# A change to a kernel

A Trainium2 kernel in raw Bass. Each change is traced through the code before it is run; then its result is given, and at the end why.

## The inputs

From the reference program:

~~~python
kernel_name = 'mk_seq_postln_d2_jaxref_r8_804cb2'
~~~

The reference program's inputs, by name, type and shape:

~~~text
L0_attn_x: float32 [2, 1024, 256]
L0_attn_w_qkv: float32 [256, 768]
L0_attn_w_out: float32 [256, 256]
L0_attn_b_out: float32 [256]
L0_ffn_W_up: float32 [1024, 256]
L0_ffn_W_gate: float32 [1024, 256]
L0_ffn_W_down: float32 [256, 1024]
L1_attn_Wq: float32 [256, 256]
L1_attn_Wkv: float32 [256, 128]
L1_attn_Wo: float32 [256, 256]
L1_attn_bo: float32 [256]
L1_ffn_w_gate: float32 [1024, 256]
L1_ffn_w_up: float32 [1024, 256]
L1_ffn_w_down: float32 [256, 1024]
~~~

## The kernel

This version passes the check below. Parts that the changes do not touch are left out, as marked.

~~~python
from contextlib import ExitStack
import numpy as np
import concourse.bass as bass
from concourse import mybir
ALU = mybir.AluOpType
ACT = mybir.ActivationFunctionType
AX = mybir.AxisListType
F32 = mybir.dt.float32
F32R = mybir.dt.float32r
BF16 = mybir.dt.bfloat16
I32 = mybir.dt.int32
P = 128
B, T, D = 2, 1024, 256
TOK = B * T
NT = TOK // P
TB = T // P
KD = D // P
H, HD = 16, 16
HG = 4
NG = H // HG
N = B * NG
E = 1024
KE = E // P
CH = 512
NC = TOK // CH
RING = 4
CT = CH // P
WIN, GLOB = 32, 64
PARTS = 3
Q_PART = (0, 0, 0, 1, 1, 2)
K_PART = (0, 1, 2, 0, 1, 0)
NPAIR = len(Q_PART)
# ... lines 33 to 36 left out
QUANT_EPS = 1e-8
# ... lines 38 to 46 left out
        self.index = index
        self.dot_rows = NPAIR * HD
        self.score_rows = self.dot_rows + (0 if index == 0 else NPOS)
        self.rows = self.score_rows + 2
# ... lines 51 to 64 left out
    lo, hi = half * CH, (half + 1) * CH
# ... lines 66 to 69 left out
def selected(layer, half, kt):
    lo, hi = columns_of(layer, half, kt)
    if layer.index == 0:
        return (kt * P, kt * P + P) if lo <= kt * P < hi else None
    j0 = key_tile(layer, kt)[0]
    a, b = max(lo, j0 - WIN), min(hi, j0 + P + WIN)
    return (a, b) if a < b else None
def plan(layer, group):
# ... lines 78 to 83 left out
    late, last = group >= 1, group == N - 1
    steps, given, given_next = [], 0, 0
    tail = [("values", nq - 1), ("evict", 1), ("norm", 1)]
    for n, (half, kt) in enumerate(quads):
# ... lines 88 to 107 left out
        if n >= 1:
            steps.append(("values", n - 1, 0))
            if quads[n - 1][0] != half:
                steps.append(("evict", quads[n - 1][0], 0))
        if n >= 2 and quads[n - 2][0] != quads[n - 1][0]:
# ... lines 113 to 120 stand in the diff
    return steps
def opening_of(layer, proj):
# ... lines 123 to 144 stand in the diff
        out.append(step)
        if step[0] == "values" and step[2] == 0:
# ... lines 147 to 153 stand in the diff
        self.nc, self.K, self.L, self.dram, self.i = nc, K, L, dram, i
        self.x_loaded = [sem(f"x_loaded{c}") for c in range(NC)] if i == 0 else None
        self.ident_loaded = sem("ident_loaded") if i == 0 else None
        self.w_loaded = sem("wqkv_loaded" + tag)
        self.ffn_loaded = sem("ffn_loaded0") if i == 0 else None
        self.xt_full = sem("xt_full" + tag)
        self.xt_act = sem("xt_act" + tag)
        self.xt_dve = sem("xt_dve" + tag)
        self.proj_full = sem("proj_full" + tag)
# ... lines 163 to 169 stand in the diff
        self.vt_done = sem("vt_done" + tag) if i == 1 else None
        self.cw_step = sem("cw_step") if i == 1 else None
        self.xc_ready = sem("xc_ready") if i == 1 else None
        self.ones_set = sem("ones_set") if i == 0 else None
        self.abs_sum = sem("abs_sum") if i == 0 else None
        self.total = sem("abs_total") if i == 0 else None
        self.tern = sem("ternary_step") if i == 0 else None
        self.width = NW = 3 * D if i == 0 else D + 2 * L.kv_width
        self.xt = prob[:].rearrange("p q h c -> p (q h c)").rearrange("p (k t) -> p k t", k=KD)
        self.part = [buf[:, BUFS - 1, :, :].rearrange("p h t -> p (h t)")[:, j * PARTS * CH:(j + 1) * PARTS * CH]
                     .rearrange("p (k c) -> p k c", k=PARTS) for buf in (K.qop, K.kop) for j in range(RING // 2)]
        self.rest = K.staging[:].rearrange("p (r c) -> p r c", r=RING)
        if i == 0:
            self.w = sb(stack, "wqkv", [P, KD, NW], F32)
# ... lines 184 to 190 stand in the diff
            self.xct, self.xc, self.vt, self.w = (t[:] for t in before_weights)
            self.cw = sb(stack, "cw", [P, 4, NT], F32)
            self.units = [(b, m, c) for b in range(B) for m in (KD, 0, 1) for c in range(2)]
            self.v_units = list(range(B))
        self.turns = [(c, s, k) for c in range(NC) for s in range(1 + i) for k in range(KD)]
# ... lines 196 to 198 left out
    def rows_of(self, m):
        return P if self.i == 0 or self.is_q(m) else self.L.kv_width
# ... lines 201 to 204 left out
    def steps(self, b):
        half, turned = len(self.units) // 2, len(self.turns) // 2
        units = [("unit", u) for u in range(b * half, (b + 1) * half)]
        turns = [("turn", n) for n in range(b * turned, (b + 1) * turned)]
        if self.i == 0:
# ... lines 210 to 226 stand in the diff
            pe.wait_ge(self.rest1, k + 1)
# ... lines 228 to 241 stand in the diff
        if i == 0 or self.is_q(m):
            g0 = b * NG + (m % KD) * (NG // KD)
            dst = (self.dram.q_parts if self.is_q(m) else self.dram.k_parts)[i][:, g0:g0 + NG // KD]
            dst = dst.rearrange("k g d (h t) -> (g d h) k t", t=T)[:, :, cols]
            sp.dma_start(dst, part[u % RING][0:r, :, :]).then_inc(self.sent[u % RING], 16)
        else:
            dst = self.dram.k_parts[i][:, b * NG:(b + 1) * NG].rearrange("k g d t -> (g d) k t")[:, :, cols]
            sp.dma_start(dst, part[u % RING][0:r, :, :]).then_inc(self.sent[u % RING], 16)
    def wait_sent(self, sp, u):
        for k in range(RING):
            sp.wait_ge(self.sent[k], 16 * self.sent_before(u, k))
    def act(self, act, what, k):
        nc, ps = self.nc, self.K.ps
        if what == "divide":
            act.wait_ge(self.cw_step, 4 * k + 1)
            nc.scalar.activation(self.cw[:, 1, CT * k:CT * k + CT], self.cw[:, 0, CT * k:CT * k + CT], ACT.Exp,
# ... lines 258 to 264 stand in the diff
                               ).then_inc(self.xt_act, 1)
        elif what == "v":
            act.wait_ge(self.v_full, k + 1)
            src = ps[:, self.bank("v", k), :]
            if self.i == 0:
                b, c = self.v_units[k]
                for j in range(2):
                    nc.scalar.copy(self.K.v_all[:, b * NG:(b + 1) * NG, 2 * c + j, :],
                                   src[:, j * D:(j + 1) * D].rearrange("p (g d) -> p g d", g=NG)
                                   ).then_inc(self.v_done, 1)
# ... lines 275 to 277 left out
        elif what == "unit":
            b, m, c = self.units[k]
            r = self.rows_of(m)
            src = ps[:, self.bank("unit", k), :]
            act.wait_ge(self.proj_full, k + 1)
            if k >= RING:
                act.wait_ge(self.sent[k % RING], 16 * self.sent_before(k, k % RING))
            nc.scalar.activation(self.part[k % RING][0:r, 0, :], src[0:r, :], ACT.Copy,
                                 scale=0.25 if self.is_q(m) else 1.0).then_inc(self.part1, 1)
            if self.i == 1 and not self.is_q(m):
                nc.scalar.copy(self.vt[r:P, b, c * CH:(c + 1) * CH], src[r:P, :]).then_inc(self.vt_done, 1)
                if c == 0:
                    nc.scalar.copy(self.vt[r:P, b, T:T + GLOB], src[r:P, 0:GLOB]).then_inc(self.vt_done, 1)
            if k >= 1:
# ... lines 292 to 297 stand in the diff
        self.nc.scalar.copy(self.part[u % RING][0:r, 1, :], self.rest[0:r, u % RING, :]).then_inc(self.part2, 1)
    def third_part(self, dve, u):
# ... lines 300 to 306 stand in the diff
            nc.vector.tensor_reduce(self.cw[:, 0, CT * k:CT * k + CT], K.x[:, CT * k:CT * k + CT, :], AX.X, ALU.add,
                                    apply_absolute_value=True).then_inc(self.cw_step, 1)
        elif what == "divide":
            tiles = slice(CT * k, CT * k + CT)
            dve.wait_ge(self.cw_step, 4 * k + 2)
            nc.vector.tensor_scalar(self.cw[:, 2, tiles], self.cw[:, 1, tiles], 1.0, None, ALU.add
                                    ).then_inc(self.cw_step, 1)
            dve.wait_ge(self.cw_step, 4 * k + 3)
# ... lines 315 to 329 stand in the diff
                                      ).then_inc(self.xt_dve, 1)
        elif what == "unit":
            b, m, c = self.units[k]
# ... lines 333 to 365 stand in the diff
        nc, K, ps, i, w = self.nc, self.K, self.K.ps, self.i, self.w
        if what in ("turn", "unit", "v"):
            self.freed(pe, (what, k))
        if what == "turn":
            c, s, half = self.turns[k]
            if i == 0 and half == 0:
                if c == 0:
                    pe.wait_ge(self.ident_loaded, 16)
                pe.wait_ge(self.x_loaded[c], 16)
# ... lines 375 to 381 stand in the diff
            bank = self.bank(what, k)
            if i == 0:
                b, c = self.v_units[k]
                for j in range(2):
                    t0 = b * T + (2 * c + j) * P
                    for half in range(KD):
                        last = nc.tensor.matmul(ps[:, bank, j * D:(j + 1) * D], self.xt[:, half, t0:t0 + P],
                                                w[:, half, 2 * D:3 * D], start=(half == 0), stop=(half == KD - 1))
            else:
                r = self.L.kv_width
                pe.wait_ge(self.vt_done, 3 * (k + 1))
                for t in range(TB):
                    j0 = GLOB + t * P
                    last = nc.tensor.transpose(ps[:, bank, t * HG * HD:(t + 1) * HG * HD],
                                               self.vt[r:P, k, j0:j0 + P], K.ident[r:P, r:P])
            last.then_inc(self.v_full, 1)
        elif what == "unit":
# ... lines 399 to 406 stand in the diff
                last = nc.tensor.matmul(ps[:, self.bank(what, k), :], w[:, half, m * P:(m + 1) * P],
                                        src[:, half, t0:t0 + CH], start=(half == 0), stop=(half == KD - 1))
            last.then_inc(self.proj_full, 1)
# ... lines 410 to 416 stand in the diff
        self.K, self.L, self.dram = K, L, dram
        self.loaded = [sem(f"operands_loaded{tag}{k}") for k in range(BUFS)]
        self.const_rows = [sem(f"constant_rows{tag}{k}") for k in range(2)]
        self.sent = [sem(f"parts_sent{tag}{k}") for k in range(RING)]
        self.loads = 2 * NPAIR + L.index
        self.consts = 1 + L.index
    def constants(self, sp, buf):
        L, kop, kpos = self.L, self.K.kop, self.dram.kpos
        sp.dma_start(kop[L.score_rows:L.rows, buf, :, :],
                     kpos[NPOS - 2:NPOS, 1:2, :].to_broadcast((2, L.key_sets, T))).then_inc(self.const_rows[buf // (BUFS - 1)], 16)
        if L.index == 1:
            sp.dma_start(kop[L.dot_rows:L.score_rows, buf, :, :], kpos).then_inc(self.const_rows[buf // (BUFS - 1)], 16)
# ... lines 429 to 435 stand in the diff
            sp.dma_start(kop[rows, buf, :, :],
                         k.rearrange("d (h t) -> d h t", t=T) if L.index == 0
                         else k.unsqueeze(1).to_broadcast((HD, L.key_sets, T))).then_inc(self.loaded[buf], 16)
        if L.index == 1:
            sp.dma_start(qop[L.dot_rows:L.score_rows, buf, :, :], self.dram.qpos[n]).then_inc(self.loaded[buf], 16)
def attend(nc, sem, sb, K, L, dram, prep):
    i = L.index
    tag = str(i)
    ps, attn, ident, identb, tri, keep = K.ps, K.attn, K.ident, K.identb, K.tri, K.keep
    RD, RS, RA = L.dot_rows, L.score_rows, L.rows
    quads = quads_of(L)
    units = units_of(L)
    NU, NX, NQ = len(units), HG * len(quads), len(quads)
    NM = HG * TB
    last_quad = [max(q for q in range(NQ) if quads[q][0] == half) for half in range(2)]
# ... lines 451 to 457 stand in the diff
    MH = HG if i == 0 else HG // 2
    v_staged = sem("v_staged" + tag)
    residual = prep.residual
    s_full = sem("s_full" + tag)
    max_done = sem("max_done" + tag)
# ... lines 463 to 471 left out
    t_full = sem("t_full" + tag)
    exp_done = sem("exp_done" + tag)
# ... lines 474 to 479 left out
    with ExitStack() as st:
# ... lines 481 to 485 left out
        prob = sb(st, "prob" + tag, [P, 2, HG, CH], F32)
        wf = K.staging
        mpart = sb(st, "mpart" + tag, [P, 2, P // 2], BF16)
        mrow = sb(st, "mrow" + tag, [P, P], BF16)
        ot = sb(st, "ot" + tag, [P, CH], F32)
# ... lines 491 to 496 stand in the diff
        block = st.enter_context(nc.Block())
        @block.sync
        def _(sp):
            def load_table(g):
                sp.dma_start(table[:, g % TABLES, :], dram.table[g % H]).then_inc(table_loaded[g % TABLES], 16)
            def send_rows(n):
                sp.wait_ge(m_copied, n + 1)
# ... lines 504 to 535 left out
            for j in range(3 if i == 1 else 0):
                if j >= 1:
                    sp.wait_ge(w_cut, 4 * j)
                wt = dram.ffn[1][j].rearrange("(k p) n -> p k n", p=P)
                sp.dma_start(wf[:].rearrange("p (k n) -> p k n", k=wt.shape[1]), wt).then_inc(w_loaded, 16)
            for n in range(N - 1):
                if 1 <= n <= N - BUFS:
                    sp.wait_ge(values_done, n * NQ)
                    operands.load(sp, n - 1 + BUFS)
                send_rows(n + 1)
        @block.gpsimd
        def _(pool):
# ... lines 548 to 558 stand in the diff
                for j in range(2):
                    pool.dma_start(K.bias[:, j, :], dram.bias[j].to_broadcast((P, D))).then_inc(K.tri_loaded, 16)
# ... lines 561 to 577 left out
            def step(group, steps):
                for what, k, later in steps:
                    n = group + later
                    if what == "exp" and k % MH == MH - 1 and diagonal[k // HG] is not None:
                        pool.wait_ge(exp_done, n * NX + (k + 1))
                        half, kt = quads[k // HG]
                        a, b = diagonal[k // HG]
                        j0, rows = key_tile(L, kt)
                        cells = prob[0:rows, k // HG % 2, k % HG + 1 - MH:k % HG + 1, a - half * CH:b - half * CH]
                        if i == 0:
                            nc.gpsimd.affine_select(out=cells, in_=cells, pattern=[[0, HG], [1, P]],
                                                    compare_op=ALU.is_ge, fill=zero, base=0, channel_multiplier=-1
                                                    ).then_inc(masked, 1)
                        else:
                            off = a - (j0 - WIN)
                            bits = cells.bitcast(I32)
                            nc.gpsimd.tensor_tensor(bits, bits, keep[0:rows, off:off + b - a].unsqueeze(1)
                                                    .to_broadcast((rows, MH, b - a)), ALU.mult
                                                    ).then_inc(masked, 1)
                    elif what == "stage":
                        if group >= 1:
                            pool.wait_ge(values_done, group * NQ)
                        if n == NG:
                            pool.wait_ge(proj.v_done, (2 - i) * len(proj.v_units))
                        stage(n, n % BUFS)
                    elif what == "cut":
                        j, cols = k // 2, slice(k % 2 * E, (k % 2 + 1) * E)
                        pool.wait_ge(w_loaded, 16 * (j + 1))
                        nc.gpsimd.tensor_copy(K.wffn[:, j, 0, cols], wf[:, cols]).then_inc(w_cut, 1)
                        pool.wait_ge(w_cut, 2 * k + 1)
                        nc.gpsimd.tensor_tensor(K.wffn[:, j, 1, cols], wf[:, cols],
# ... lines 609 to 616 stand in the diff
            for t in range(NT):
                nc.gpsimd.tensor_tensor(K.x[:, t, :], K.x[:, t, :], K.bias[:, i, :], ALU.add).then_inc(residual, 1)
            pool.wait_ge(residual, NT)
            all_groups(step)
        @block.vector
        def _(dve):
            def step(group, steps):
                for what, k, later in steps:
                    n = group + later
                    if what == "max":
                        h, qt, lo, hi = units[k]
# ... lines 628 to 640 left out
                        nc.vector.tensor_tensor_reduce(out=sums[k % 2][:, lo:hi], in0=scores, in1=mask, scale=1.0,
                                                       scalar=LOWEST, op0=ALU.add, op1=ALU.max,
                                                       accum_out=maxes[:, h, qt:qt + 1]).then_inc(max_done, 1)
# ... lines 644 to 659 left out
                    elif what == "norm":
# ... lines 661 to 663 left out
                        side = ps[:, SIDE, :].rearrange("p (a d) -> p a d", d=2 * HD)
# ... lines 665 to 679 left out
        def _(act):
            def step(group, steps):
                for what, k, later in steps:
                    n = group + later
                    if what == "exp":
                        half, kt = quads[k // HG]
                        lo, hi = columns_of(L, half, kt)
                        rows = key_tile(L, kt)[1]
                        q = k // HG
                        if k % HG == 0 and n * NQ + q >= 2:
# ... lines 690 to 696 stand in the diff
                        if k == 1:
                            act.wait_ge(o_turned, n * 2 + 1)
                        nc.scalar.copy(ot[:], ps[:, O_BANK, :]).then_inc(evicted, 1)
                    elif what in Projection.STEPS:
                        proj.act(act, what, k)
                    elif what in Preparation.STEPS:
                        prep.act(act, what, k)
            if i == 0:
                act.dma_start(proj.w[:], dram.wq[0].rearrange("(k p) n -> p k n", p=P)).then_inc(proj.w_loaded, 16)
            else:
                act.dma_start(proj.w[:, :, 0:D], dram.wq[1].rearrange("(k p) n -> p k n", p=P)
                              ).then_inc(proj.w_loaded, 16)
                act.dma_start(proj.w[:, :, D:proj.width], dram.wkv.rearrange("(k p) n -> p k n", p=P)
                              ).then_inc(proj.w_loaded, 16)
# ... lines 711 to 713 left out
        def _(pe):
            def score(k, par):
                h, qt, lo, hi = units[k]
                i0 = qt * P
                for a, b in cut(lo, hi):
                    last = nc.tensor.matmul(ps[:, S_BANK + 2 * (k % S_SLOTS) + a // CH, a % CH:a % CH + b - a],
# ... lines 720 to 733 stand in the diff
                start = True
                for v, a, b in ((1, 0, j0 + WIN), (2, j0 + WIN, j0 + 3 * WIN), (0, j0 + 3 * WIN, T)):
                    a, b = max(a, lo), min(b, hi)
                    if a < b:
                        last = mm(a, b, kop[0:RA, par, v, j0:j0 + rows], q[:, a:b], start)
                        start = False
                return last
            def values(qd, par):
                half, kt = quads[qd]
                lo, hi = columns_of(L, half, kt)
                vt_ = kt if key_tile(L, kt)[1] == P else TB
                opening = qd == 0 or quads[qd - 1][0] != half
# ... lines 746 to 751 left out
                for h in range(HG):
                    last = nc.tensor.matmul(ps[32 * h:32 * h + 32, O_BANK, lo % CH:lo % CH + hi - lo],
# ... lines 754 to 756 left out
                return last
            def step(group, steps):
                for what, k, later in steps:
                    n = group + later
                    b = n % BUFS
# ... lines 762 to 769 stand in the diff
                            pe.wait_ge(loaded[b], (n // BUFS + 1) * (16 * operands.loads))
                        if n * NU + k >= S_SLOTS:
                            pe.wait_ge(max_done, n * NU + (k + 1 - S_SLOTS))
                        score(k, b).then_inc(s_full, 1)
                    elif what == "rows":
# ... lines 775 to 777 left out
                        nc.tensor.transpose(ps[:, SIDE, :].bitcast(BF16)[:, 0:P],
                                            mpart[:].rearrange("p k u -> p (k u)"), identb[:]).then_inc(m_turned, 1)
                    elif what == "exp":
                        if n == 0 and k == 0:
                            proj.wait_all_read(pe)
# ... lines 783 to 791 stand in the diff
                            pe.wait_ge(evicted, n * 2 + 1)
                        elif k == 0 and n >= 1:
                            pe.wait_ge(evicted, n * 2)
                        pe.wait_ge(exp_done, n * NX + HG * (k + 1))
                        if diagonal[k] is not None:
                            pe.wait_ge(masked, HG // MH * (n * upto[-1] + upto[k]))
                        values(k, b).then_inc(values_done, 1)
                    elif what == "norm":
# ... lines 800 to 806 left out
                        for j in range(CT):
                            last = nc.tensor.transpose(ps[:, SIDE, j * P:(j + 1) * P], ot[:, j * P:(j + 1) * P],
# ... lines 809 to 816 left out
class Preparation:
    STEPS = ("gather", "turn_attn", "copy_attn", "project", "add", "inverse", "normalise", "turn_x", "high", "low")
    def __init__(self, nc, sem, sb, stack, K, L):
        tag = str(L.index)
        self.nc, self.K = nc, K
# ... lines 822 to 827 left out
        self.y_full = sem("y_full" + tag)
        self.n_full = sem("n_full" + tag)
        self.n_hi = sem("n_hi" + tag)
        self.n_lo = sem("n_lo" + tag)
        self.gate_full = sem("gate_full" + tag)
        self.added = [sem(f"added{tag}{s}") for s in range(2)]
# ... lines 834 to 839 left out
        self.wo = sb(stack, "wo" + tag, [P, KD, D], F32)
        self.ag = K.staging[:, 0:CT * D].rearrange("p (t d) -> p t d", t=CT)
# ... lines 842 to 848 stand in the diff
            t0 = CT * c % TB
            g0 = (CT * c // TB) * NG
# ... lines 851 to 885 left out
    def normalise(self, dve, c, second):
# ... lines 887 to 892 left out
    def inverse(self, pool, c, second):
# ... lines 894 to 901 left out
    def act(self, act, what, c):
        nc = self.nc
        if what == "high":
            if c >= 2:
                act.wait_ge(self.gate_full, KE * (c - 1))
            for k in range(KD):
                act.wait_ge(self.n_full, c * KD + k + 1)
                nc.scalar.copy(self.xs[:, c % 2, 0, k, :], self.bank(c, k)).then_inc(self.n_hi, 1)
    def pe(self, pe, what, c):
# ... lines 911 to 916 stand in the diff
                for j in range(CT):
                    last = nc.tensor.transpose(self.bank(c, k)[:, j * P:(j + 1) * P], self.ag[:, j, k * P:(k + 1) * P],
# ... lines 919 to 936 stand in the diff
                                               K.x[:, CT * c + j, k * P:(k + 1) * P], K.ident[:])
                last.then_inc(self.n_full, 1)
def feed_forward(nc, sem, sb, K, L, dram, prep):
    i = L.index
    tag = str(i)
    ps, x = K.ps, K.x
    last_layer = i == 1
    up_full = sem("up_full" + tag)
    gate_full = prep.gate_full
    silu_done = sem("silu_done" + tag)
    hid = sem("hid" + tag)
    h_hi = sem("h_hi" + tag)
    h_lo = sem("h_lo" + tag)
# ... lines 950 to 958 stand in the diff
        sg = sb(st, "sg" + tag, [P, 2, CH], F32)
        hf = sb(st, "hf" + tag, [P, 2, CH], F32)
        w = K.wffn
# ... lines 962 to 1075 left out
def build(nc, dram):
    layers = (Layer(0), Layer(1))
    dram.q_parts = [nc.dram_tensor(f"q_parts{i}", (PARTS, N, HD, HG * T), BF16, kind="Internal").ap()
                    for i in range(2)]
    dram.k_parts = [nc.dram_tensor(f"k_parts{i}", (PARTS, N, HD, (HG, 1)[i] * T), BF16, kind="Internal").ap()
                    for i in range(2)]
    with ExitStack() as top:
        def sb(stack, name, shape, dt):
            return stack.enter_context(nc.sbuf_tensor(name, shape, dt))
        def sem(name):
            return top.enter_context(nc.semaphore(name))
        K = Chip()
        K.ps = top.enter_context(nc.psum_tensor("ps", [P, 8, CH], F32))
        K.x = sb(top, "x", [P, NT, D], F32)
        K.ident = sb(top, "ident", [P, P], F32)
        K.identb = sb(top, "identb", [P, P], BF16)
        K.tri = sb(top, "tri", [P, T], BF16)
        K.keep = sb(top, "keep", [P, P + 2 * WIN], I32)
        K.tri_loaded = sem("const_loaded")
        K.ones = sb(top, "ones", [P, P], F32)
        K.power = sb(top, "power", [P, CT], F32)
        K.scales = sb(top, "scales", [P, 3], F32)
        K.bias = sb(top, "bias", [P, 2, D], F32)
        for L in layers:
            with ExitStack() as layer:
                with ExitStack() as early:
# ... lines 1102 to 1108 stand in the diff
                K.attn = sb(layer, f"attn{L.index}", [P, N, TB, HG * HD], F32)
                K.staging = sb(layer, f"staging{L.index}", [P, KD * E], F32)
                prep = Preparation(nc, sem, sb, layer, K, L)
                with ExitStack() as values:
# ... lines 1113 to 1115 left out
                    K.operands = Operands(nc, sem, K, L, dram)
                    attend(nc, sem, sb, K, L, dram, prep)
                feed_forward(nc, sem, sb, K, L, dram, prep)
# ... lines 1119 to 1121 left out
def three_parts(a):
    parts = []
# ... lines 1124 to 1128 left out
def constants():
# ... lines 1130 to 1134 left out
    high, low, unit = (pos // P * P).astype(np.float32), (pos % P).astype(np.float32), np.ones(T, np.float32)
# ... lines 1136 to 1175 left out
    dram = Dram()
    dram.x, dram.out = t["x"], out
    dram.ident, dram.identb, dram.tri, dram.keep = t["ident"], t["identb"], t["tri"], t["keep"]
    dram.kpos, dram.qpos, dram.table = t["kpos"], t["qpos"], t["table"]
    dram.wq, dram.wkv = (t["w_qkv0"], t["w_q1"]), t["w_kv1"]
    dram.wo, dram.bias = (t["w_out0"], t["w_out1"]), (t["b_out0"], t["b_out1"])
    dram.ffn = ((t["up0"], t["gate0"], t["down0"]), (t["gate1"], t["up1"], t["down1"]))
# ... lines 1183 to 1185 left out
~~~

## The check

Each version is built for the chip and then run in the instruction-level simulator with its race detector on. The run must end, and the outputs must be finite and agree with the reference within bounds. A version can fail by a data race, a semaphore race, a deadlock, NaN or inf, wrong values, a read of memory that it has not written, or a refusal by the build. The simulator fills memory that was never written with NaN and refuses most reads of bytes that still belong to an earlier tile.

## Change 1, to the kernel above

~~~diff
--- before.py
+++ after.py
@@ -113,8 +113,8 @@
             steps.append(("norm", quads[n - 2][0], 0))
         if n == rows_at and stream:
             steps.append(("rows", 0, 1))
-        if last and layer.index == 0 and n < 3:
-            steps.append(("ternary", n, 0))
+        if layer.index == 0 and 1 <= group <= 3 and selected(layer, half, kt) is None:
+            steps.append(("ternary", 4 * (group - 1) + kt, 0))
     if last:
         steps += [(what, k, 0) for what, k in tail]
         steps = with_preparation(steps, nq)
@@ -123,22 +123,25 @@
     first = proj.steps(0)
     behind = proj.steps(1) + [("flush", 0)]
     maxima = [("max", u, 1) for u in range(len(units_of(layer)))]
+    end = []
     if layer.index == 0:
-        at = first.index(("unit", 6))
-        first[at:at] = [("abs", j) for j in range(3)] + [("total", 0), ("threshold", 0)]
+        behind += [("abs", j) for j in range(3)]
+        end = [("total", 0, 0), ("threshold", 0, 0)]
     out = [(what, k, 0) for what, k in first]
     for n, unit in enumerate(maxima):
         out.append(unit)
         upto = [-(-len(behind) * m // (len(maxima) - 2)) for m in (n, n + 1)]
         out += [(what, k, 0) for what, k in behind[upto[0]:upto[1]]]
-    return out + [("parts", 0, 1), ("rows", 0, 1)]
+    return out + end + [("parts", 0, 1), ("rows", 0, 1)]
 def with_preparation(steps, nq):
     at = {2: [("gather", 0), ("turn_attn", 0), ("copy_attn", 0), ("gather", 1)],
-          4: [("project", 0), ("add", 0), ("turn_attn", 1), ("copy_attn", 1)],
-          5: [("inverse", 0)],
-          6: [("project", 1), ("add", 1), ("normalise", 0)],
-          7: [("inverse", 1)],
-          8: [("turn_x", 0), ("high", 0), ("low", 0), ("normalise", 1)],
+          3: [("project", 0)],
+          4: [("project", 1), ("add", 0)],
+          5: [("inverse", 0), ("turn_attn", 1), ("copy_attn", 1)],
+          6: [("project", 2), ("normalise", 0)],
+          7: [("project", 3), ("add", 1)],
+          8: [("inverse", 1)],
+          9: [("turn_x", 0), ("high", 0), ("low", 0), ("normalise", 1)],
           10: [("turn_x", 1), ("high", 1), ("low", 1)]}
     out = []
     for step in steps:
@@ -147,7 +150,7 @@
             out += [(what, c, 0) for what, c in at.get(step[1], ())]
     return out
 class Projection:
-    BANKS = (4, 5, 6)
+    BANKS, SIDE = (4, 5, 6), 7
     STEPS = ("weigh", "divide", "scale", "turn", "unit", "flush", "v", "abs", "total", "threshold", "ternary")
     def __init__(self, nc, sem, sb, stack, K, L, dram, prep, prob, before_weights):
         i, tag = L.index, str(L.index)
@@ -163,7 +166,7 @@
         self.part1 = sem("part1_done" + tag)
         self.rest1 = sem("rest1_done" + tag)
         self.part2 = sem("part2_done" + tag)
-        self.part3 = sem("part3_done" + tag)
+        self.part3 = [sem(f"part3_done{b}" + tag) for b in range(B)]
         self.sent = K.operands.sent
         self.v_full = sem("v_full" + tag)
         self.v_done = sem("v_done" + tag)
@@ -184,7 +187,8 @@
             self.wsum = sb(stack, "wsum", [P, 3], F32)
             self.thr = sb(stack, "thr", [P, 2, 3], F32)
             self.raw = [before_weights[0][:, j, :] for j in range(3)]
-            self.below = prep.xs[:].rearrange("p r s k c -> p (r s k c)")[:, 0:KD * E]
+            spare = prep.xs[:].rearrange("p r s k c -> p (r s k c)")
+            self.below, self.above = spare[:, 0:KD * E], spare[:, KD * E:]
             self.units = [(b, m, c) for b in range(B) for p in range(KD) for c in range(2) for m in (p, KD + p)]
             self.v_units = [(b, c) for b in range(B) for c in range(TB // 2)]
         else:
@@ -210,17 +214,22 @@
             vs = [("v", v) for v in range(b * 4, b * 4 + 4)]
             first = [o for j in range(4) for o in (*units[2 * j:2 * j + 2], vs[j])]
             return turns + first
+        if b == 1:
+            return turns + units + [("v", 1)]
         out = []
-        for j, c in enumerate((2 * b, 2 * b + 1)):
-            out += [("weigh", c), *turns[4 * j:4 * j + 2], ("divide", c), ("scale", c), *turns[4 * j + 2:4 * j + 4]]
-        return out + units + [("v", b)]
+        for c in range(2):
+            out += [("weigh", c), *turns[4 * c:4 * c + 2], ("divide", c), ("scale", c), *turns[4 * c + 2:4 * c + 4]]
+        out += [*units[:3], ("weigh", 2), *units[3:5], ("weigh", 3), units[5], ("v", 0)]
+        return out + [(what, c) for c in (2, 3) for what in ("divide", "scale")]
     def freed(self, pe, step):
         at = self.items.index(step) - len(self.BANKS)
         if at >= 0:
             self.wait_read(pe, *self.items[at])
     def wait_read(self, pe, what, k):
         if what == "turn":
-            pe.wait_ge(self.xt_dve if self.turns[k][2] else self.xt_act, k // KD + 1)
+            mine = self.copied_by_dve(k)
+            count = sum(self.copied_by_dve(n) == mine for n in range(k + 1))
+            pe.wait_ge(self.xt_dve if mine else self.xt_act, count)
         elif what == "v":
             pe.wait_ge(self.v_done, (2 - self.i) * (k + 1))
         else:
@@ -228,14 +237,24 @@
             if self.copies_before(k + 1):
                 pe.wait_ge(self.vt_done, self.copies_before(k + 1))
     def wait_all_read(self, pe):
-        pe.wait_ge(self.xt_act, len(self.turns) // 2)
-        pe.wait_ge(self.xt_dve, len(self.turns) // 2)
+        self.wait_turned(pe, len(self.turns) - 1)
         for what, k in (("v", len(self.v_units) - 1), ("unit", len(self.units) - 1)):
             self.wait_read(pe, what, k)
+    def half(self):
+        return len(self.units) // 2
+    def wait_third(self, engine, u):
+        b = u // self.half()
+        engine.wait_ge(self.part3[b], u % self.half() + 1)
+    def wait_turned(self, pe, n):
+        by_dve = [self.copied_by_dve(m) for m in range(n + 1)]
+        pe.wait_ge(self.xt_act, by_dve.count(False))
+        pe.wait_ge(self.xt_dve, by_dve.count(True))
+    def copied_by_dve(self, n):
+        return n < len(self.turns) // 2 and self.turns[n][2] == 1
     def send(self, sp, u):
         b, m, c = self.units[u]
         part, i = self.part, self.i
-        sp.wait_ge(self.part3, u + 1)
+        self.wait_third(sp, u)
         sp.wait_ge(self.part2, u + 1)
         r = self.rows_of(m)
         cols = slice(c * CH, (c + 1) * CH)
@@ -258,7 +277,7 @@
                                  scale=-1.0).then_inc(self.cw_step, 1)
         elif what == "turn":
             c, s, half = self.turns[k]
-            if half == 0:
+            if not self.copied_by_dve(k):
                 act.wait_ge(self.xt_full, k + 1)
                 dst = self.xct if s else self.xt
                 nc.scalar.copy(dst[:, half, c * CH:(c + 1) * CH], ps[:, self.bank("turn", k), :]
@@ -292,6 +311,12 @@
                 self.second_part(act, k - 1)
         elif what == "flush":
             self.second_part(act, len(self.units) - 1)
+        elif what == "abs":
+            act.wait_ge(self.ffn_loaded, 16 * 3)
+            if k >= 1:
+                act.wait_ge(self.abs_sum, k)
+            nc.scalar.activation(self.below, self.raw[k], ACT.Abs, accum_out=self.wsum[:, k:k + 1]
+                                 ).then_inc(self.abs_sum, 1)
     def second_part(self, act, u):
         r = self.rows_of(self.units[u][1])
         act.wait_ge(self.rest1, u + 1)
@@ -300,7 +325,27 @@
         r = self.rows_of(self.units[u][1])
         dve.wait_ge(self.part2, u + 1)
         self.nc.vector.tensor_tensor(self.part[u % RING][0:r, 2, :], self.rest[0:r, u % RING, :],
-                                     self.part[u % RING][0:r, 1, :], ALU.subtract).then_inc(self.part3, 1)
+                                     self.part[u % RING][0:r, 1, :], ALU.subtract).then_inc(self.part3[0], 1)
+    def third_part_behind(self, pool, u):
+        r = self.rows_of(self.units[u][1])
+        pool.wait_ge(self.part2, u + 1)
+        self.nc.gpsimd.tensor_tensor(self.part[u % RING][0:r, 2, :], self.rest[0:r, u % RING, :],
+                                     self.part[u % RING][0:r, 1, :], ALU.subtract).then_inc(self.part3[1], 1)
+    def pool(self, pool, what, k):
+        nc = self.nc
+        if what == "unit" and k - 1 >= self.half():
+            self.third_part_behind(pool, k - 1)
+        elif what == "flush":
+            self.third_part_behind(pool, len(self.units) - 1)
+        elif what == "ternary":
+            j, cols = k // 4, slice(k % 4 * CH, (k % 4 + 1) * CH)
+            pool.wait_ge(self.tern, 3 + 3 * k)
+            for which, side in enumerate((self.above, self.below)):
+                nc.gpsimd.tensor_scalar(side[:, cols], self.raw[j][:, cols], self.thr[:, which, j:j + 1], 0.0,
+                                        (ALU.is_gt, ALU.is_lt)[which], ALU.add).then_inc(self.tern, 1)
+            pool.wait_ge(self.tern, 5 + 3 * k)
+            nc.gpsimd.tensor_tensor(self.K.wffn[:, j, 0, cols], self.above[:, cols].bitcast(F32),
+                                    self.below[:, cols].bitcast(F32), ALU.subtract).then_inc(self.tern, 1)
     def dve(self, dve, what, k):
         nc, K, ps = self.nc, self.K, self.K.ps
         if what == "weigh":
@@ -315,15 +360,15 @@
             nc.vector.reciprocal(self.cw[:, 3, tiles], self.cw[:, 2, tiles]).then_inc(self.cw_step, 1)
         elif what == "scale":
             dve.wait_ge(self.cw_step, 4 * k + 4)
-            if k >= 1:
-                dve.wait_ge(self.xt_full, self.turns.index((k - 1, 1, 1)) + 1)
+            if k >= 2:
+                dve.wait_ge(self.xt_full, self.turns.index((k - 2, 1, 1)) + 1)
             for t in range(CT):
-                nc.vector.tensor_scalar(self.xc[:, t, :], K.x[:, CT * k + t, :],
+                nc.vector.tensor_scalar(self.xc[:, k % 2 * CT + t, :], K.x[:, CT * k + t, :],
                                         self.cw[:, 3, CT * k + t:CT * k + t + 1], None, ALU.mult
                                         ).then_inc(self.xc_ready, 1)
         elif what == "turn":
             c, s, half = self.turns[k]
-            if half == 1:
+            if self.copied_by_dve(k):
                 dve.wait_ge(self.xt_full, k + 1)
                 dst = self.xct if s else self.xt
                 nc.vector.tensor_copy(dst[:, half, c * CH:(c + 1) * CH], ps[:, self.bank("turn", k), :]
@@ -333,33 +378,20 @@
             r = self.rows_of(m)
             dve.wait_ge(self.part1, k + 1)
             if k >= RING:
-                dve.wait_ge(self.part3, k - RING + 1)
+                self.wait_third(dve, k - RING)
             nc.vector.scalar_tensor_tensor(
                 out=self.rest[0:r, k % RING, :], in0=ps[0:r, self.bank("unit", k), :],
                 scalar=0.25 if self.is_q(m) else 1.0, in1=self.part[k % RING][0:r, 0, :],
                 op0=ALU.mult, op1=ALU.subtract).then_inc(self.rest1, 1)
-            if k >= 1:
+            if 1 <= k <= self.half():
                 self.third_part(dve, k - 1)
-        elif what == "flush":
-            self.third_part(dve, len(self.units) - 1)
-        elif what == "abs":
-            dve.wait_ge(self.ffn_loaded, 16 * 3)
-            nc.vector.tensor_reduce(self.wsum[:, k:k + 1], self.raw[k], AX.X, ALU.add,
-                                    apply_absolute_value=True).then_inc(self.abs_sum, 1)
         elif what == "threshold":
             dve.wait_ge(self.total, 1)
-            nc.vector.tensor_scalar(K.scales[:], ps[:, 0, 0:3], 1.0 / (D * E), QUANT_EPS, ALU.mult,
+            nc.vector.tensor_scalar(K.scales[:], ps[:, self.SIDE, 0:3], 1.0 / (D * E), QUANT_EPS, ALU.mult,
                                     ALU.add).then_inc(self.tern, 1)
             dve.wait_ge(self.tern, 1)
             for s in range(2):
                 nc.vector.tensor_scalar(self.thr[:, s, :], K.scales[:], 0.5 - s, None, ALU.mult).then_inc(self.tern, 1)
-        elif what == "ternary":
-            dve.wait_ge(self.tern, 3 + 2 * k)
-            nc.vector.tensor_scalar(self.below, self.raw[k], self.thr[:, 1, k:k + 1], None, ALU.is_lt
-                                    ).then_inc(self.tern, 1)
-            dve.wait_ge(self.tern, 4 + 2 * k)
-            nc.vector.scalar_tensor_tensor(out=K.wffn[:, k, 0, :], in0=self.raw[k], scalar=self.thr[:, 0, k:k + 1],
-                                           in1=self.below.bitcast(F32), op0=ALU.is_gt, op1=ALU.subtract).then_inc(self.tern, 1)
     def bank(self, what, k):
         return self.BANKS[self.items.index((what, k)) % len(self.BANKS)]
     def pe(self, pe, what, k):
@@ -375,7 +407,7 @@
             if s == 1 and half == 0:
                 pe.wait_ge(self.xc_ready, CT * (c + 1))
             for j in range(CT):
-                src = self.xc[:, j, half * P:(half + 1) * P] if s else K.x[:, CT * c + j, half * P:(half + 1) * P]
+                src = self.xc[:, c % 2 * CT + j, half * P:(half + 1) * P] if s else K.x[:, CT * c + j, half * P:(half + 1) * P]
                 last = nc.tensor.transpose(ps[:, self.bank(what, k), j * P:(j + 1) * P], src, K.ident[:])
             last.then_inc(self.xt_full, 1)
         elif what == "v":
@@ -399,8 +431,7 @@
             b, m, c = self.units[k]
             if k % (len(self.units) // 2) == 0:
                 pe.wait_ge(self.w_loaded, 16 * (1 + i))
-            pe.wait_ge(self.xt_act, (b * 2 + c + 1) * (1 + i))
-            pe.wait_ge(self.xt_dve, (b * 2 + c + 1) * (1 + i))
+            self.wait_turned(pe, (b * 2 + c + 1) * (1 + i) * KD - 1)
             src = self.xct if i == 1 and self.is_q(m) else self.xt
             t0 = b * T + c * CH
             for half in range(KD):
@@ -410,7 +441,7 @@
         elif what == "total":
             pe.wait_ge(self.abs_sum, 3)
             pe.wait_ge(self.ones_set, 1)
-            nc.tensor.matmul(ps[:, 0, 0:3], K.ones[:], self.wsum[:], start=True, stop=True).then_inc(self.total, 1)
+            nc.tensor.matmul(ps[:, self.SIDE, 0:3], K.ones[:], self.wsum[:], start=True, stop=True).then_inc(self.total, 1)
 class Operands:
     def __init__(self, nc, sem, K, L, dram):
         tag = str(L.index)
@@ -429,7 +460,7 @@
     def load(self, sp, n):
         L, qop, kop, buf = self.L, self.K.qop, self.K.kop, n % BUFS
         for r in range(NPAIR):
-            rows = slice(HD * r, HD * (r + 1))
+            rows = slice(r, NPAIR * HD, NPAIR)
             sp.dma_start(qop[rows, buf, :, :].rearrange("p h t -> p (h t)"),
                          self.dram.q_parts[L.index][Q_PART[r], n]).then_inc(self.loaded[buf], 16)
             k = self.dram.k_parts[L.index][K_PART[r], n]
@@ -451,7 +482,8 @@
     operands, qop, kop = K.operands, K.qop, K.kop
     loaded = operands.loaded
     S_SLOTS = 2
-    S_BANK, T_BANK, O_BANK, SIDE = 0, 4, 6, 7
+    S_BANK, O_BANK, SIDE = 0, 6, 7
+    T_BANKS, LAST_T_BANKS = (4, 5), (4, 5, 2, 3)
     table_loaded = [sem(f"alibi_table_loaded{k}") for k in range(TABLES)] if i == 1 else None
     fills = sem("constants_filled" + tag)
     FILLS = 2 + i
@@ -491,6 +523,10 @@
         rec = sb(st, "rec" + tag, [P, 2, CT * HG], F32)
         proj = Projection(nc, sem, sb, st, K, L, dram, prep, prob, K.before_weights)
         opening = opening_of(L, proj)
+        def exp_slots(n):
+            return LAST_T_BANKS if n == N - 1 else T_BANKS
+        def t_bank(n, k):
+            return exp_slots(n)[k % len(exp_slots(n))]
         def all_groups(step):
             for n in range(N):
                 step(n, plan(L, n))
@@ -548,11 +584,6 @@
             if i == 0:
                 nc.gpsimd.memset(K.ones[:], 1.0).then_inc(proj.ones_set, 1)
                 nc.gpsimd.memset(K.power[:], -0.5).then_inc(proj.ones_set, 1)
-                pool.wait_ge(proj.x_loaded[NC - 1], 16)
-                for j, wt in enumerate(dram.ffn[0]):
-                    wt = wt.rearrange("(k p) n -> p k n", p=P)
-                    pool.dma_start(proj.raw[j].rearrange("p (k n) -> p k n", k=wt.shape[1]), wt
-                                   ).then_inc(proj.ffn_loaded, 16)
                 pool.dma_start(K.identb[:], dram.identb).then_inc(K.tri_loaded, 16)
                 pool.dma_start(K.tri[:], dram.tri).then_inc(K.tri_loaded, 16)
                 pool.dma_start(K.keep[:], dram.keep).then_inc(K.tri_loaded, 16)
@@ -609,8 +640,17 @@
                                                 K.wffn[:, j, 0, cols].bitcast(F32), ALU.subtract).then_inc(w_cut, 1)
                     elif what == "inverse":
                         prep.inverse(pool, k, 0)
+                    elif what in Projection.STEPS:
+                        proj.pool(pool, what, k)
             zero = nc.gpsimd.to_reg(0.0) if i == 0 else None
-            pool.wait_ge(proj.v_done, (4, 1)[i] * 2 // (1 + i))
+            if i == 0:
+                pool.wait_ge(loaded[0], 16 * operands.loads)
+                for j, wt in enumerate(dram.ffn[0]):
+                    wt = wt.rearrange("(k p) n -> p k n", p=P)
+                    pool.dma_start(proj.raw[j].rearrange("p (k n) -> p k n", k=wt.shape[1]), wt
+                                   ).then_inc(proj.ffn_loaded, 16)
+            step(-1, opening)
+            pool.wait_ge(proj.v_done, (8, 1)[i])
             stage(0, 0)
             pool.wait_ge(proj.xt_full, len(proj.turns))
             pool.wait_ge(K.tri_loaded, 16 * 5)
@@ -690,7 +730,7 @@
                             act.wait_ge(values_done, n * NQ + (q - 1))
                         act.wait_ge(t_full, n * NX + (k + 1))
                         nc.scalar.activation(prob[0:rows, q % 2, k % HG, lo % CH:lo % CH + hi - lo],
-                                             ps[0:rows, T_BANK + k % 2, lo % CH:lo % CH + hi - lo],
+                                             ps[0:rows, t_bank(n, k), lo % CH:lo % CH + hi - lo],
                                              ACT.Exp).then_inc(exp_done, 1)
                     elif what == "evict":
                         act.wait_ge(values_done, n * NQ + (last_quad[k] + 1))
@@ -720,14 +760,14 @@
                                             qop[0:RD, par, h, i0:i0 + P],
                                             kop[0:RD, par, h if i == 0 else 0, a:b], start=True, stop=True)
                 return last
-            def shifted(k, par):
+            def shifted(k, par, bank):
                 half, kt = quads[k // HG]
                 h = k % HG
                 lo, hi = columns_of(L, half, kt)
                 j0, rows = key_tile(L, kt)
                 q = qop[0:RA, par, h, :]
                 def mm(a, b, lhs, rhs, start):
-                    return nc.tensor.matmul(ps[0:rows, T_BANK + k % 2, a % CH:a % CH + b - a], lhs, rhs, start=start,
+                    return nc.tensor.matmul(ps[0:rows, bank, a % CH:a % CH + b - a], lhs, rhs, start=start,
                                             stop=True, skip_group_check=True)
                 if i == 0:
                     return mm(lo, hi, kop[0:RA, par, h, j0:j0 + P], q[:, lo:hi], True)
@@ -762,8 +802,6 @@
                     if what == "max":
                         if k == 0:
                             if n == 0:
-                                if i == 0:
-                                    pe.wait_ge(proj.tern, 1)
                                 pe.wait_ge(operands.const_rows[0], 16 * operands.consts * (BUFS - 1))
                             elif n == BUFS - 1:
                                 pe.wait_ge(operands.const_rows[1], 16 * operands.consts)
@@ -783,9 +821,12 @@
                         if k == 0:
                             pe.wait_ge(m_sent, n * 32 + 32)
                             pe.wait_ge(v_staged, (n + 1) * (1 + i))
-                        if n * NX + k >= 2:
-                            pe.wait_ge(exp_done, n * NX + (k - 1))
-                        shifted(k, b).then_inc(t_full, 1)
+                        slots = len(exp_slots(n))
+                        if n == N - 1 and k == len(T_BANKS):
+                            pe.wait_ge(max_done, N * NU)
+                        if k >= slots or (n >= 1 and k < len(T_BANKS)):
+                            pe.wait_ge(exp_done, n * NX + k + 1 - (slots if k >= slots else len(T_BANKS)))
+                        shifted(k, b, t_bank(n, k)).then_inc(t_full, 1)
                     elif what == "values":
                         half = quads[k][0]
                         if k > 0 and half != quads[k - 1][0]:
@@ -842,7 +883,7 @@
         self.at = K.staging[:, CT * D:].rearrange("p (k c) -> p k c", k=KD)
         self.xs = sb(stack, "xs" + tag, [P, 2, 2, KD, CH], F32R)
     def bank(self, c, k):
-        return self.K.ps[:, (0, 2, 6, 6)[c] + k, :]
+        return self.K.ps[:, (0, 0, 6, 6)[c] + k, :]
     def dve(self, dve, what, c):
         nc, K = self.nc, self.K
         if what == "gather":
@@ -911,6 +952,8 @@
         nc, K = self.nc, self.K
         if what == "turn_attn":
             pe.wait_ge(self.gathered, c + 1)
+            if c == 1:
+                pe.wait_ge(self.added[0], 2)
             if c == 3:
                 pe.wait_ge(self.n_lo, KD * c)
             for k in range(KD):
@@ -919,18 +962,22 @@
                                                K.ident[:])
                 last.then_inc(self.a_full, 1)
         elif what == "project":
+            c, half = c // 2, c % 2
             if c == 0:
                 pe.wait_ge(self.wo_loaded, 16)
             pe.wait_ge(self.a_done, KD * (c + 1))
-            for half in range(2):
-                for j in range(2 * half, 2 * half + 2):
-                    for k in range(KD):
-                        last = nc.tensor.matmul(self.bank(c, half)[:, (j % 2) * D:(j % 2 + 1) * D],
-                                                self.at[:, k, j * P:(j + 1) * P], self.wo[:, k, :],
-                                                start=(k == 0), stop=(k == KD - 1))
-                last.then_inc(self.y_full, 1)
+            for j in range(2 * half, 2 * half + 2):
+                for k in range(KD):
+                    last = nc.tensor.matmul(self.bank(c, half)[:, (j % 2) * D:(j % 2 + 1) * D],
+                                            self.at[:, k, j * P:(j + 1) * P], self.wo[:, k, :],
+                                            start=(k == 0), stop=(k == KD - 1))
+            last.then_inc(self.y_full, 1)
         elif what == "turn_x":
             pe.wait_ge(self.normal[0], CT * (c + 1))
+            if c == 0:
+                pe.wait_ge(self.added[0], 4)
+            elif c == 1:
+                pe.wait_ge(self.n_lo, KD)
             for k in range(KD):
                 for j in range(CT):
                     last = nc.tensor.transpose(self.bank(c, k)[:, j * P:(j + 1) * P],
@@ -950,9 +997,9 @@
     down_full = sem("down_full" + tag)
     stored = sem("stored" + tag)
     pairs = [(0, 0), (0, 1)] if i == 0 else [(0, 0), (0, 1), (1, 0)]
-    between = {0: [("gather", 2)], 1: [("turn_attn", 2), ("copy_attn", 2)], 4: [("project", 2), ("add", 2)],
+    between = {0: [("gather", 2)], 1: [("turn_attn", 2), ("copy_attn", 2)], 4: [("project", 4), ("project", 5), ("add", 2)],
                5: [("inverse", 2), ("gather", 3)], 7: [("normalise", 2)], 9: [("turn_x", 2), ("high", 2), ("low", 2)],
-               12: [("turn_attn", 3), ("copy_attn", 3)], 14: [("project", 3), ("add", 3)], 15: [("inverse", 3)],
+               12: [("turn_attn", 3), ("copy_attn", 3)], 14: [("project", 6), ("project", 7), ("add", 3)], 15: [("inverse", 3)],
                17: [("normalise", 3)], 19: [("turn_x", 3), ("high", 3), ("low", 3)]}
     with ExitStack() as st:
         hs = sb(st, "hs" + tag, [P, KE, 2, CH], F32R)
@@ -1102,7 +1149,7 @@
                     if L.index == 0:
                         K.before_weights = [sb(early, "raw", [P, 3, KD * E], F32)]
                     else:
-                        K.before_weights = [sb(early, "xct", [P, KD, TOK], F32), sb(early, "xc", [P, CT, D], F32),
+                        K.before_weights = [sb(early, "xct", [P, KD, TOK], F32), sb(early, "xc", [P, 2 * CT, D], F32),
                                             sb(early, "vt", [P, B, T + GLOB], F32),
                                             sb(early, "wqkv1", [P, KD, D + 2 * L.kv_width], F32)]
                 K.wffn = sb(layer, f"ffn_parts{L.index}", [P, 3, 1 + L.index, KD * E], F32R)
~~~

### Trace

1. The diff, hunk by hunk.
 - `plan`: the `ternary` steps move to groups 1 to 3, and are now 12.
 - `opening_of`: `abs` goes behind, `total` and `threshold` to the end.
 - `with_preparation`, `between`: `project` becomes half steps.
 - Projection: `SIDE` bank 7, `part3` a list of two, `above` in `prep.xs`.
 - `steps`: layer 1 reorders `weigh`, `divide`, `scale`.
 - `wait_read`, `wait_turned`, `copied_by_dve`: counts on `xt_act`, `xt_dve`.
 - ACT gains `abs`; Pool gains third parts and `ternary`; DVE loses both.
 - `scale`: `xc` double buffered.
 - `load`: partition rows strided by 6.
 - Exp banks: (4,5), and (4,5,2,3) in the last group.
 - Pool: weight load moved, `step(-1, opening)` added.
 - Preparation: c=1 moves to banks 0,1, with waits on `added` and `n_lo`.
 - `build`: `xc` grows to `2 * CT`.

2. Ternary indices. `selected` is None in layer 0 when `kt * P` lies outside the half. For half 1 that is kt 0 to 3, so each group gives four steps and k runs 0 to 11. `threshold` raises `tern` to 3. Step k=0 waits 3, two compares give 5, the wait is 5, and the subtract gives 6. Step 11 waits 36 and ends at 39. Columns end at 4*512 = 2048 = KD*E. The counts close if the quads ascend, as the omitted `quads_of` would have to give.

3. Do `raw` and `wffn` clash? `early` closes before `wffn` is allocated, and both take 24576 bytes per partition in layer 0, so they probably alias. The subtract writes only the chunk `[j, cols]` whose two compares finished by `tern >= 5+3k`. All `abs` reads end before `total`. No unread chunk is overwritten.

4. Bank 7 for `total`. Does the `rows` transpose overwrite columns 0:3 too early? DVE runs `threshold`, then `dve.wait_ge(self.tern, 1)`, which fires after the read of the bank, and only then `parts`. `rows` follows `parts` in the step list, but the wait lines of `rows` are left out. With the usual wait on the parts the order holds. Removing PE's wait on `tern` before `max` is consistent, since bank 0 is no longer used by `total`.

5. Third parts, layer 0, half = 8. DVE does u = 0..7 at k = 1..8. Pool does u = 8..14 at k = 9..15, and `flush` does 15. `wait_third` for u=8 asks `part3[1] >= 1`, for u=15 asks 8. Each semaphore has one incrementing engine. Pool first waits on `loaded[0]`; group 0 needs units 0 to 3, whose third parts are on DVE, so there is no cycle through Pool.

6. `xt` counts, layer 0: 8 turns, DVE copies turns 1 and 3, ACT the other six. The unit at b=1, c=1 waits `wait_turned(7)`: act 6, dve 2. Layer 1: 16 turns, DVE copies 1, 3, 5, 7; the last unit waits act 12, dve 4. Both match the copies issued.

7. `xc` in layer 1. `scale` 2 reuses slots 0..3 and waits `xt_full >= 4`, past turn (0,1,1). `scale` 3 waits 8, past turn (1,1,1). PE waits `xc_ready >= 4*(c+1)`. The buffer reuse is ordered. The four early tensors take 16384 + 8192 + 8704 + 3072 = 36352 bytes if `kv_width` is 64, below the 49152 of the layer's `wffn` allocated in the same place.

8. `cw_step` in layer 1. The incrementers are `weigh` (DVE), the Exp of `divide` (ACT), then the add and the reciprocal of `divide` (DVE). The waits are numbered `4*k+1` (ACT), `4*k+2`, `4*k+3` and, in `scale`, `4*k+4`. That numbering assumes that `weigh k+1` comes after the reciprocal of k. For c=0 and c=1 it does: the values go 1,2,3,4 then 5,6,7,8.
 The new list continues `*units[:3], ("weigh", 2), *units[3:5], ("weigh", 3), units[5], ("v", 0)`, then `divide` 2, `scale` 2, `divide` 3, `scale` 3. So `weigh` 2 gives 9 and `weigh` 3 gives 10, before `divide` 2.
 ACT's `wait_ge(self.cw_step, 4 * k + 1)` = 9 is met rightly. DVE's `wait_ge(self.cw_step, 4 * k + 2)` = 10 should stand for the Exp of chunk 2, but `weigh` 3 already supplies the 10.

9. Could another wait order the Exp before DVE's add? On DVE, the steps between `weigh` 3 and that add are unit 5 (`part1 >= 6`, `wait_third` of unit 1) and third part 4 (`part2 >= 5`). All of these concern ACT work that stands before Exp 2 in ACT's order. ACT still has `v` 0 to copy, after `v_full >= 1`, before the Exp. Nothing orders the Exp before the add.
 Is `weigh` 3's increment at least ordered before the Exp's? ACT's last wait on DVE before it is `rest1 >= 5` in `second_part(4)`, incremented by unit 4, which precedes `weigh` 3 in DVE's list. PE's `v` waits on `vt_done`, which ACT raises. Nothing puts `weigh` 3 before the Exp, so either increment may be the one that brings 10.

10. Consequences. The add reads `cw[:, 1, 8:12]`, possibly before the Exp writes it. If the Exp came early, the count is 11 before the add ends, so the reciprocal's wait of 11 passes without the add, and `scale`'s wait of 12 passes on the add's increment without the reciprocal. The Trainium skill's VectorE page says that a same-engine read after write is not made safe by the DRAIN. Chunk 3 is numbered right again: five increments after 8 give 13, the Exp 14.

11. Remaining places. `slice(r, NPAIR * HD, NPAIR)` gives 16 partitions in dim 0 with step 6, the same permutation for q and k, so the dot product stands. Last-group exps: k=2 waits `max_done >= N*NU` before bank 2; k>=4 waits `exp_done` of k-4; k=0,1 wait the previous group's exps. `turn_attn` 1 waits `added[0] >= 2`, `turn_x` 0 waits 4, `turn_x` 1 waits `n_lo >= KD`; the increments stand in omitted lines. No fault is shown there.

12. Weighing. Layer 0 closes as far as it is printed. In layer 1, DVE's wait for `cw_step >= 10` can be met by `weigh` 3 or by the Exp, with no order between the two. This is in the program on every schedule. The unordered read of `cw[:, 1, 8:12]` against ACT's write follows from the same wait and could be named a data race instead, or show as unwritten bytes. The primary fault is the ambiguous wait, so a semaphore race is the forecast.

Verdict before the run: it fails with a semaphore race (chance of passing: 4 in 100).

### Result

The version failed with a semaphore race.

~~~text
SemaphoreRace: DVE (I-6838) waits for semaphore $239 cw_step >= 10, which can be met by DVE (I-6831) (incremented it to 10) and also by Activation (I-7937) (incremented it to 11): on hardware the wait may pass after either.
~~~

## Trying a fix

Steps 8 and 9 found it: DVE I-6838 is the add of chunk 2 waiting for 10, I-6831 is `weigh` 3, and Activation's I-7937 is the Exp. Adjacent chunks need separate counters; two by parity suffice and keep the early `weigh` 3.

~~~diff
--- before.py
+++ after.py
@@ -172,5 +172,5 @@
         self.v_done = sem("v_done" + tag)
         self.vt_done = sem("vt_done" + tag) if i == 1 else None
-        self.cw_step = sem("cw_step") if i == 1 else None
+        self.cw_step = [sem(f"cw_step{s}") for s in range(2)] if i == 1 else None
         self.xc_ready = sem("xc_ready") if i == 1 else None
         self.ones_set = sem("ones_set") if i == 0 else None
@@ -273,7 +273,7 @@
         nc, ps = self.nc, self.K.ps
         if what == "divide":
-            act.wait_ge(self.cw_step, 4 * k + 1)
+            act.wait_ge(self.cw_step[k % 2], 4 * (k // 2) + 1)
             nc.scalar.activation(self.cw[:, 1, CT * k:CT * k + CT], self.cw[:, 0, CT * k:CT * k + CT], ACT.Exp,
-                                 scale=-1.0).then_inc(self.cw_step, 1)
+                                 scale=-1.0).then_inc(self.cw_step[k % 2], 1)
         elif what == "turn":
             c, s, half = self.turns[k]
@@ -351,14 +351,14 @@
         if what == "weigh":
             nc.vector.tensor_reduce(self.cw[:, 0, CT * k:CT * k + CT], K.x[:, CT * k:CT * k + CT, :], AX.X, ALU.add,
-                                    apply_absolute_value=True).then_inc(self.cw_step, 1)
+                                    apply_absolute_value=True).then_inc(self.cw_step[k % 2], 1)
         elif what == "divide":
             tiles = slice(CT * k, CT * k + CT)
-            dve.wait_ge(self.cw_step, 4 * k + 2)
+            dve.wait_ge(self.cw_step[k % 2], 4 * (k // 2) + 2)
             nc.vector.tensor_scalar(self.cw[:, 2, tiles], self.cw[:, 1, tiles], 1.0, None, ALU.add
-                                    ).then_inc(self.cw_step, 1)
-            dve.wait_ge(self.cw_step, 4 * k + 3)
-            nc.vector.reciprocal(self.cw[:, 3, tiles], self.cw[:, 2, tiles]).then_inc(self.cw_step, 1)
+                                    ).then_inc(self.cw_step[k % 2], 1)
+            dve.wait_ge(self.cw_step[k % 2], 4 * (k // 2) + 3)
+            nc.vector.reciprocal(self.cw[:, 3, tiles], self.cw[:, 2, tiles]).then_inc(self.cw_step[k % 2], 1)
         elif what == "scale":
-            dve.wait_ge(self.cw_step, 4 * k + 4)
+            dve.wait_ge(self.cw_step[k % 2], 4 * (k // 2) + 4)
             if k >= 2:
                 dve.wait_ge(self.xt_full, self.turns.index((k - 2, 1, 1)) + 1)
~~~

Chunks 0 and 2 count 1 to 8 on one semaphore, chunks 1 and 3 on the other. `weigh` 2 and 3 come after `scale` 0 and 1 on DVE, so each wait has one possible last increment. The patch adds one semaphore; the total is not printed, but likely fits. The larger risk is a second fault hidden so far, in the last group or the feed-forward part, where many lines are left out. A pass is more likely than not. Chance of passing: 77 in 100.

The patched version passed the check.

The run confirms that two counters by parity remove the race, and it shows no hidden fault; the patched version was not run on a chip. This cures the fault: only the Exp of chunk 2 can now bring the even counter to 6. The early `weigh` 3 and every other part of the change stay, for one more semaphore. "Adjacent chunks need separate counters" is too strong: `weigh` 3 moved behind `divide` 2 would also close it.

## Why change 1 failed

The message names the wait for 10 and the two increments that can meet it. The rule is that, where each increment is 1 as here, an increment which a wait does not count must be ordered after the wait, or after the increments that the wait counts. The wait for 10 counts `weigh` 2 and the Exp of chunk 2. It does not count `weigh` 3, which stands before the wait on DVE and is not ordered after the Exp.

Before the change, layer 1's list put `weigh`, `divide` and `scale` of one chunk before the next `weigh`. That protected the same wait lines.

A chip could be harmed too (not run): by the code, DVE's own `weigh` 3 can release the add, which reads `cw[:, 1, tiles]` while ACT may not have written it.

The trace in hindsight. The forecast of the trace was right, and by the real cause. Steps 8 and 9 decided it, and both the message and the patched version's pass bear them out.

Three details are false, and none changes the forecast. Step 1 says that DVE loses both the third parts and `ternary`, but DVE keeps the third parts of the first half of the units, as step 5 says. Step 9 says that all of DVE's waits there concern ACT work, but the wait for the third part of unit 1 is on `part3[0]`, which DVE itself increments. Step 9 also calls `rest1 >= 5` ACT's last wait on DVE before the Exp, but `act.wait_ge(self.cw_step, 4 * k + 1)` comes later; `weigh` 2 meets it, so it does not order `weigh` 3 either. Recounted: 39 for `tern`, 12 and 4 for the layer 1 turns, 36352 bytes, and 13 and 14 for chunk 3 all hold.

Steps 2, 4 and 11 leaned on left-out lines (`quads_of`, the waits of `rows`, the increments of `added`), and step 3 on a probable aliasing. The patched version keeps all of those lines, so the check raises nothing there; on a chip they stay not run. The early read in step 10 is gone in the patched version.

To carry over. When steps are reordered so that one stage of a later chunk runs before an earlier chunk is finished, recount every wait on a semaphore that several stages or engines share: a formula such as `4 * k + 2` assumes that chunks do not interleave.
